# A change to a kernel

A Trainium2 kernel in Tile. Each change is traced through the code before it is run; then its result is given, and at the end why.

## The inputs

From the reference program:

~~~python
kernel_name = 'mk_recurrent_d1_jaxref_r4_863e00'
~~~

The reference program's inputs, by name, type and shape:

~~~text
L0_attn_src: float32 [4, 2048, 256]
L0_attn_Wq: float32 [256, 1024]
L0_attn_bq: float32 [1024]
L0_attn_Wk: float32 [256, 1024]
L0_attn_bk: float32 [1024]
L0_attn_Wv: float32 [256, 1024]
L0_attn_bv: float32 [1024]
L0_attn_Wo: float32 [1024, 256]
L0_attn_bo: float32 [256]
L0_attn_W1: float32 [256, 1024]
L0_attn_b1: float32 [1024]
L0_attn_W2: float32 [1024, 256]
L0_attn_b2: float32 [256]
L0_attn_g1: float32 [256]
L0_attn_be1: float32 [256]
L0_attn_g2: float32 [256]
L0_attn_be2: float32 [256]
L0_ffn_w_gate: float32 [704, 256]
L0_ffn_w_up: float32 [704, 256]
L0_ffn_w_down: float32 [256, 704]
~~~

## The kernel

This version passes the check below.

~~~python
from contextlib import ExitStack, nullcontext
import concourse.bass as bass
import concourse.tile as tile
from concourse import mybir
from concourse.masks import make_identity
from concourse._compat import with_exitstack
F32 = mybir.dt.float32
BF16 = mybir.dt.bfloat16
U16 = mybir.dt.uint16
AF = mybir.ActivationFunctionType
ALU = mybir.AluOpType
AX = mybir.AxisListType
P = 128
LN_EPS = 1e-5
Z_EPS = 1e-6
BLK = 16
@with_exitstack
def linear_attention_gated_by_fp4_ffn(
    ctx: ExitStack,
    tc: tile.TileContext,
    src: bass.AP,
    Wq: bass.AP,
    bq: bass.AP,
    Wk: bass.AP,
    bk: bass.AP,
    Wv: bass.AP,
    bv: bass.AP,
    Wo: bass.AP,
    bo: bass.AP,
    W1: bass.AP,
    b1: bass.AP,
    W2: bass.AP,
    b2: bass.AP,
    g1: bass.AP,
    be1: bass.AP,
    g2: bass.AP,
    be2: bass.AP,
    w_gate: bass.AP,
    w_up: bass.AP,
    w_down: bass.AP,
    out: bass.AP,
):
    nc = tc.nc
    B, S, D = src.shape
    HD = Wq.shape[1]
    DH = 64
    FF = W1.shape[1]
    I = w_gate.shape[0]
    ND = D // P
    NH = HD // P
    NF = FF // P
    NI = -(-I // P)
    TAIL = I - (NI - 1) * P
    IH = I // 2
    TB = 2
    T = TB * P
    NB = S // T
    NBLK = B * NB
    HALF = 512
    NSUB = 2 * NB
    const = ctx.enter_context(tc.tile_pool(name="const", bufs=1))
    batch = ctx.enter_context(tc.tile_pool(name="batch", bufs=2))
    work = ctx.enter_context(tc.tile_pool(name="work", bufs=2))
    small = ctx.enter_context(tc.tile_pool(name="small", bufs=4))
    dram = ctx.enter_context(tc.tile_pool(name="dram", bufs=2 * NB, space=bass.MemoryType.DRAM))
    ps = ctx.enter_context(tc.tile_pool(name="ps", bufs=4, space=bass.MemoryType.PSUM))
    pacc = ctx.enter_context(tc.tile_pool(name="pacc", bufs=2, space=bass.MemoryType.PSUM))
    def mm_tile(name):
        return ps.tile([P, 512], F32, tag="mm", name=name)
    def acc_tile(name, tag="acc"):
        return pacc.tile([P, 512], F32, tag=tag, name=name)
    def rows_of(dst, n):
        b, bi = divmod(n, NB)
        return dst[b, bi * T : (bi + 1) * T, :].rearrange("(p j) d -> p j d", j=TB)
    def mm(*args, **kw):
        return tc.keep_in_program_order(nc.tensor.matmul(*args, **kw))
    def tr(*args, **kw):
        return tc.keep_in_program_order(nc.tensor.transpose(*args, **kw))
    in_order = [True]
    class Ordered:
        def __init__(self, engine):
            self.engine = engine
        def __getattr__(self, name):
            op = getattr(self.engine, name)
            def call(*args, **kw):
                ins = op(*args, **kw)
                return tc.keep_in_program_order(ins) if in_order[0] else ins
            return call
    vector, scalar = Ordered(nc.vector), Ordered(nc.scalar)
    x_k = {}
    def load_x(n):
        x_k[n] = work.tile([P, TB, D], F32, tag="x_k", name=f"x_k_{n}")
        nc.sync.dma_start(x_k[n], rows_of(src, n))
    def load_when(dep, t, v, eng=nc.sync):
        if dep is not None:
            first = t[:1, 0, :1] if len(t.shape) == 3 else t[:1, :1]
            nc.gpsimd.tensor_copy(first, dep[:1, :1])
        eng.dma_start(t, v)
    def as_rows(v):
        return v.rearrange("(o f) -> o f", o=1).to_broadcast([P, v.shape[0]])
    load_x(0)
    wk_sb = const.tile([P, ND, HD], F32, name="wk_sb")
    wk_r = Wk.rearrange("(c p) f -> p c f", p=P)
    bk1 = const.tile([P, HD], F32, name="bk1")
    def load_wk(f, eng):
        fs = slice(f * HALF, (f + 1) * HALF)
        eng.dma_start(wk_sb[:, :, fs], wk_r[:, :, fs])
        eng.dma_start(bk1[:, fs], as_rows(bk[fs]))
    load_wk(0, nc.scalar)
    load_x(1)
    load_wk(1, nc.scalar)
    ident = const.tile([P, P], F32, name="ident")
    make_identity(nc, ident)
    warm = mm_tile("warm")
    for _ in range(24):
        tr(warm[:, :P], ident, ident)
    neg_half = const.tile([P, TB], F32, name="neg_half")
    nc.gpsimd.memset(neg_half, -0.5)
    neg_one = const.tile([P, 1], F32, name="neg_one")
    nc.gpsimd.memset(neg_one, -1.0)
    ones = const.tile([P, P], F32, name="ones")
    nc.gpsimd.memset(ones, 1.0)
    wq_sb = const.tile([P, ND, HD], F32, name="wq_sb")
    w1_sb = const.tile([P, ND, FF], F32, name="w1_sb")
    w2_sb = const.tile([P, NF, D], F32, name="w2_sb")
    row_tiles = {
        name: const.tile([P, 1, D], F32, name=f"{name}_r")
        for name in ("bo", "g1", "shift", "g2", "be2")
    }
    rows = {name: t.to_broadcast([P, TB, D]) for name, t in row_tiles.items()}
    def by_chunks(w):
        return w.rearrange("(c p) f -> p c f", p=P)
    def load_row(name, v, dep):
        load_when(dep, row_tiles[name][:, 0, :], as_rows(v))
    later = {
        0: [lambda dep: load_row("bo", bo, dep)],
        2: [lambda dep: load_when(dep, wq_sb, by_chunks(Wq))],
        3: [lambda dep: load_when(dep, w1_sb, by_chunks(W1))],
        4: [
            lambda dep: load_row("g1", g1, dep),
            lambda dep: load_row("shift", be1, dep),
            lambda dep: load_row("g2", g2, dep),
            lambda dep: load_row("be2", be2, dep),
        ],
        5: [lambda dep: load_when(dep, w2_sb, by_chunks(W2))],
    }
    cols = {}
    def add_b2(dep):
        b2_r = work.tile([P, D], F32, tag="s", name="b2_r", bufs=1)
        load_when(dep, b2_r, as_rows(b2))
        shift = row_tiles["shift"][:, 0, :]
        nc.gpsimd.tensor_tensor(shift, shift, b2_r, ALU.add)
    def small_constants():
        vs = (("bq", bq), ("b1", b1), ("bv", bv), ("g1", g1), ("be1", be1))
        n = sum(v.shape[0] // P for _, v in vs)
        brow = work.tile([n, P], F32, tag="z", name="brow", bufs=1)
        r = 0
        for name, v in vs:
            k = v.shape[0] // P
            nc.sync.dma_start(brow[r : r + k, :], v.rearrange("(c p) -> c p", p=P))
            cols[name] = (r, r + k)
            r += k
        yield
        pb = mm_tile("pb")
        tr(pb[:, :n], brow, ident[:n, :n])
        bcol = const.tile([P, n], F32, name="bcol")
        vector.tensor_copy(bcol, pb[:, :n])
        for name, (lo, hi) in cols.items():
            cols[name] = bcol[:, lo:hi]
        vector.tensor_scalar(cols["bq"], cols["bq"], 1.0, None, ALU.add)
        yield
    low = 1.5 * 2.0**22
    scaled = {}
    def fp4_scale(x, am, name):
        nb = x.shape[1]
        rs = small.tile([P, I // BLK], F32, tag="rs", name=f"rs_{name}")[:, :nb]
        vector.tensor_reduce(am, x, AX.X, ALU.max, apply_absolute_value=True)
        vector.tensor_scalar(am, am, -1.0 / 6.0, -1e-12, ALU.mult, ALU.min)
        vector.reciprocal(rs, am)
        return rs
    def fp4_grid(x, rs, y, out, name, issue=None):
        fp4_rounded(fp4_scaled(x, rs, y, name, issue), y, out)
    def fp4_scaled(x, rs, y, name, issue=None):
        nb = x.shape[1]
        m = work.tile([P, I // BLK, BLK], BF16, tag="ym", name=f"m_{name}")[:, :nb, :]
        vector.scalar_tensor_tensor(
            y, x, 1.0 - 2.0**-24, rs.unsqueeze(2).to_broadcast([P, nb, BLK]), ALU.mult, ALU.mult
        )
        with tc.issue_after(issue) if issue is not None else nullcontext():
            scaled["last"] = scalar.activation(m, y, AF.Abs, scale=2.0**22).ins
        return m
    def fp4_rounded(m, y, out):
        vector.scalar_tensor_tensor(y, m, low, y, ALU.max, ALU.add)
        for dst, lo, hi in out:
            vector.scalar_tensor_tensor(
                dst, m[:, lo:hi, :], low, y[:, lo:hi, :], ALU.max, ALU.subtract
            )
    def blocks(x):
        return x.rearrange("p (k e) -> p k e", e=BLK)
    wgu = const.tile([P, ND, 2 * I], F32, name="wgu")
    wd = const.tile([P, NI, D], F32, name="wd")
    nc.gpsimd.memset(wd[TAIL:, NI - 1, :], 0.0)
    NCH = NI + ND
    XBLK = NI * P // BLK
    grid = const.tile([P, NCH * TB, P], BF16, name="grid")
    scale = const.tile([P, NCH * P // BLK, TB], F32, name="scale")
    nc.gpsimd.memset(scale, 0.0)
    qT = const.tile([P, NCH, T], F32, name="qT")
    grid_h = grid[:, : NI * TB, :].rearrange("p (j c) f -> p j (c f)", j=TB)
    nc.gpsimd.memset(grid_h[:, :, I:], 0.0)
    grid_x = grid[:, NI * TB :, :].rearrange("p (c j) f -> p c j f", j=TB)
    def quantize_weight(w, n, name):
        am = small.tile([P, I // BLK], F32, tag="am", name=f"am_{name}")[:, : n // BLK]
        w3 = blocks(w[:, :n])
        rs = fp4_scale(w3, am, name)
        m = fp4_scaled(w3, rs, w3, name)
        yield
        fp4_rounded(m, w3, [(w3, 0, n // BLK)])
        vector.tensor_tensor(
            w3, w3, am.unsqueeze(2).to_broadcast([P, n // BLK, BLK]), ALU.mult
        )
        yield
    def quantize_gu(ks):
        w = work.tile([P, I], F32, tag="h", name=f"wgu_{ks[0]}")
        for i, k in enumerate(ks):
            lo, hi = k * P, (k + 1) * P
            cs = slice(i * D, (i + 1) * D)
            if hi <= I:
                nc.sync.dma_start(w[:, cs], w_gate[lo:hi, :])
            elif lo >= I:
                nc.sync.dma_start(w[:, cs], w_up[lo - I : hi - I, :])
            else:
                nc.sync.dma_start(w[: I - lo, cs], w_gate[lo:I, :])
                nc.sync.dma_start(w[I - lo :, cs], w_up[: hi - I, :])
        yield from quantize_weight(w, len(ks) * D, f"wgu_{ks[0]}")
        for i, k in enumerate(ks):
            pt = mm_tile(f"pwgu_{k}")
            for c in range(ND):
                lo = i * D + c * P
                tr(pt[:, c * P : (c + 1) * P], w[:, lo : lo + P], ident)
            scalar.copy(
                wgu[:, :, k * P : (k + 1) * P], pt[:, : ND * P].rearrange("p (c k) -> p c k", c=ND)
            )
        yield
    def load_down():
        w = work.tile([P, ND, I], F32, tag="big", name="w_down")
        nc.sync.dma_start(w, w_down.rearrange("(k p) i -> p k i", p=P))
        return w
    def quantize_down(w, k):
        yield from quantize_weight(w[:, k, :], I, f"wd_{k}")
        for i0 in range(0, NI, 4):
            n = min(4, NI - i0)
            pt = mm_tile(f"pwd_{k}_{i0}")
            for i in range(n):
                cols = slice((i0 + i) * P, min((i0 + i + 1) * P, I))
                wide = cols.stop - cols.start
                tr(pt[:wide, i * P : (i + 1) * P], w[:, k, cols], ident)
            for lo, hi, rows_ in ((0, n, P),) if i0 + n < NI else ((0, n - 1, P), (n - 1, n, TAIL)):
                scalar.copy(
                    wd[:rows_, i0 + lo : i0 + hi, k * P : (k + 1) * P],
                    pt[:rows_, lo * P : hi * P].rearrange("p (i t) -> p i t", t=P),
                )
        yield
    def stats(x, name, js=range(TB)):
        j0, j1 = js[0], js[-1] + 1
        mv = small.tile([P, TB, 2], F32, tag="mv", name=f"mv_{name}")
        rstd = small.tile([P, TB], F32, tag="rstd", name=f"rstd_{name}")
        for j in js:
            st = small.tile([P, 6], F32, tag="st", name=f"st_{name}_{j}")
            vector.bn_stats(st, x[:, j, :])
            vector.bn_aggr(mv[:, j, :], st)
        vector.tensor_scalar(rstd[:, j0:j1], mv[:, j0:j1, 1], LN_EPS, None, ALU.add)
        nc.gpsimd.tensor_tensor(rstd[:, j0:j1], rstd[:, j0:j1], neg_half[:, j0:j1], ALU.pow)
        return mv, rstd
    def normalize(dst, x, mv, rstd):
        for j in range(TB):
            vector.tensor_scalar(
                dst[:, j, :], x[:, j, :], mv[:, j, 0:1], rstd[:, j : j + 1],
                ALU.subtract, ALU.mult,
            )
    def transposes(x, name):
        pt = mm_tile(f"pt_{name}").rearrange("p (c t) -> p c t", c=ND)
        for c in range(ND):
            for j in range(TB):
                tr(
                    pt[:, c, j * P : (j + 1) * P], x[:, j, c * P : (c + 1) * P], ident
                )
        return pt
    def apart(x, name, tag, bufs):
        half = x.bitcast(U16).rearrange("p j (c f h) -> p h c j f", c=ND, h=2)
        xp = work.tile([P, 2, ND, TB, P], U16, tag=tag, name=f"apart_{name}", bufs=bufs)
        for h in range(2):
            scalar.copy(xp[:, h], half[:, h])
        xpT = work.tile([P, 2, ND * T], U16, tag="kk", name=f"apartT_{name}", bufs=3)
        nc.sync.dma_start(
            xpT.rearrange("p h (m t) -> p (h m) t", t=P),
            xp.rearrange("p h c j f -> p (h c j f)"),
            transpose=True,
        )
        return xpT
    def together(xT, xpT, issue):
        with tc.issue_after(issue):
            return scalar.copy(xT.bitcast(U16).rearrange("p c (t h) -> p h (c t)", h=2), xpT)
    xn_d, xnT_d = {}, {}
    keys = {}
    def keys_stats(n):
        if n not in x_k:
            load_x(n)
        return stats(x_k[n], f"0_{n}")
    def keys_norm(n, mv, rstd):
        xn = work.tile([P, TB, D], F32, tag="xn_k", name=f"xn_k_0_{n}", bufs=3)
        normalize(xn, x_k.pop(n), mv, rstd)
        xn_d[n] = dram.tile([P, TB, D], F32, tag="xn_d", name=f"xn_d_{n}")
        nc.sync.dma_start(xn_d[n], xn)
        return xn
    def keys_xnT(n, xn):
        xnT = work.tile([P, ND, T], F32, tag="xnT_k", name=f"xnT_k_0_{n}", bufs=3)
        scalar.copy(xnT, transposes(xn, f"k_{n}"))
        store_xnT(n, xnT)
        return xnT
    def store_xnT(n, xnT):
        xnT_d[n] = dram.tile([P, ND, T], F32, tag="xnT_d", name=f"xnT_d_{n}")
        nc.sync.dma_start(xnT_d[n], xnT)
    def keys_in(b, sub):
        f, bi = divmod(sub, NB)
        n = b * NB + bi
        if f == 0:
            keys[b, sub] = [keys_norm(n, *keys_stats(n))]
        else:
            xn = work.tile([P, TB, D], F32, tag="xn_k", name=f"xn_k_1_{n}", bufs=3)
            xnT = work.tile([P, ND, T], F32, tag="xnT_k", name=f"xnT_k_1_{n}", bufs=3)
            keys[b, sub] = [xn, xnT]
            nc.sync.dma_start(xn, xn_d[n])
            nc.sync.dma_start(xnT, xnT_d[n])
    def keys_apart(b, sub):
        f, bi = divmod(sub, NB)
        if f == 0:
            n = b * NB + bi
            keys[b, sub].append(apart(keys[b, sub][0], f"k_{n}", "e", 3))
    def keys_T(b, sub, issue=None):
        f, bi = divmod(sub, NB)
        if f > 0:
            return
        n = b * NB + bi
        xn, *apartT = keys[b, sub]
        xnT = work.tile([P, ND, T], F32, tag="xnT_k", name=f"xnT_k_0_{n}", bufs=3)
        if apartT:
            together(xnT, apartT[0], issue)
        else:
            scalar.copy(xnT, transposes(xn, f"k_{n}"))
        store_xnT(n, xnT)
        keys[b, sub] = [xn, xnT]
    def key_sums(b, f, tag):
        keys[b, "acc", f] = batch.tile([P, HALF], F32, tag="kacc", name=f"kacc_{b}_{f}")
        keys[b, "pxk", f] = [acc_tile(f"pxk_{b}_{f}_{d}", tag) for d in range(ND)]
    def key_product(xnT, f, j, nm):
        fs = slice(f * HALF, (f + 1) * HALF)
        pk = mm_tile(f"pk_{nm}_{j}")
        for c in range(ND):
            mm(
                pk, xnT[:, c, j * P : (j + 1) * P], wk_sb[:, c, fs],
                start=c == 0, stop=c == ND - 1,
            )
        k1 = work.tile([P, HALF], F32, tag="q1", name=f"k1_{nm}_{j}", bufs=3)
        vector.tensor_tensor(k1, pk, bk1[:, fs], ALU.add)
        e = work.tile([P, HALF], F32, tag="e", name=f"ek_{nm}_{j}", bufs=3)
        keys["exp"] = scalar.activation(e, k1, AF.Exp, bias=neg_one).ins
        return k1, e
    def key_elu(b, f, k1, e, nm, first):
        kacc = keys[b, "acc", f]
        kk = work.tile([P, HALF], F32, tag="kk", name=f"kk_{nm}", bufs=3)
        ins = vector.scalar_tensor_tensor(kk, e, 1.0, k1, ALU.min, ALU.max)
        if first:
            nc.gpsimd.tensor_copy(kacc, kk)
        else:
            nc.gpsimd.tensor_tensor(kacc, kacc, kk, ALU.add)
        return kk, ins.ins
    def key_xk(b, f, xn, j, kk, first, last):
        for d in range(ND):
            mm(keys[b, "pxk", f][d], xn[:, j, d * P : (d + 1) * P], kk, start=first, stop=last)
    def keys_k(b, sub):
        f, bi = divmod(sub, NB)
        xn, xnT = keys[b, sub]
        if bi == 0:
            key_sums(b, f, "pxk")
        kks = []
        for j in range(TB):
            nm = f"{b}_{sub}"
            kk, ins = key_elu(
                b, f, *key_product(xnT, f, j, nm), f"{nm}_{j}", bi == 0 and j == 0
            )
            kks.append(kk)
        keys[b, sub].append(kks)
        return ins
    def keys_xk(b, sub):
        f, bi = divmod(sub, NB)
        xn, _, kks = keys.pop((b, sub))
        for j in range(TB):
            key_xk(b, f, xn, j, kks[j], bi == 0 and j == 0, bi == NB - 1 and j == TB - 1)
    kh, m_sb = {}, {}
    def m_of_half(b, f, dep=None, ahead=False):
        nm = f"{b}_{f}"
        fs = slice(f * HALF, (f + 1) * HALF)
        wv = batch.tile([P, ND, HALF], F32, tag="wv", name=f"wv_{nm}", bufs=1)
        load_when(dep, wv, by_chunks(Wv)[:, :, fs])
        wo = batch.tile([P, 4, D], F32, tag="wo", name=f"wo_{nm}", bufs=1)
        load_when(dep, wo, by_chunks(Wo)[:, 4 * f : 4 * f + 4, :])
        if ahead:
            yield
        if f == 0:
            kh[b] = batch.tile([P, NH, 32], F32, tag="kh", name=f"kh_{b}")
            nc.gpsimd.memset(kh[b], 0.0)
        m = m_sb[b, f] = batch.tile([P, 4, D], F32, tag="m", name=f"m_{nm}", bufs=3)
        kacc = keys.pop((b, "acc", f))
        pxk = keys.pop((b, "pxk", f))
        xk = batch.tile([P, ND, HALF], F32, tag="xk", name=f"xk_{nm}", bufs=1)
        for d in range(ND):
            scalar.copy(xk[:, d, :], pxk[d])
        pks = mm_tile(f"pks_{nm}")
        mm(pks[:1, :], ones[:, 0:1], kacc, start=True, stop=True)
        krow = work.tile([P, HALF], F32, tag="x1T", name=f"krow_{nm}", bufs=1)[:1, :]
        scalar.copy(krow, pks[:1, :])
        k_d = dram.tile([1, HALF], F32, tag="k_d", name=f"k_d_{nm}", bufs=2)
        nc.sync.dma_start(k_d, krow)
        yield
        ksum = work.tile([P, 4, P], F32, tag="ksum", name=f"ksum_{nm}", bufs=1)
        nc.sync.dma_start(
            ksum, k_d.rearrange("o (c f) -> o c f", c=4).to_broadcast([P, 4, P])
        )
        own = work.tile([P, 4, P], F32, tag="kv", name=f"own_{nm}", bufs=1)
        kcol = small.tile([P, 4], F32, tag="kcol", name=f"kcol_{nm}")
        vector.tensor_tensor(own, ksum, ident.unsqueeze(1).to_broadcast([P, 4, P]), ALU.mult)
        vector.tensor_reduce(kcol, own, AX.X, ALU.add)
        for i in range(2):
            hs = slice(i * DH, (i + 1) * DH)
            r0 = 2 * f + i
            vector.tensor_copy(kh[b][hs, 4 * f : 4 * f + 4, r0], kcol[hs, :])
        yield
        pkv = mm_tile(f"pkv_{nm}")[:, : 4 * DH].rearrange("p (c f) -> p c f", c=4)
        kv = work.tile([P, 4, P], F32, tag="kv", name=f"kv_{nm}", bufs=1)
        nc.gpsimd.memset(kv, 0.0)
        for ci in range(4):
            for d in range(ND):
                for h in range(2):
                    cs = slice(ci * P + h * DH, ci * P + (h + 1) * DH)
                    mm(
                        pkv[h * DH : (h + 1) * DH, ci, :], wv[:, d, cs], xk[:, d, cs],
                        start=d == 0, stop=d == ND - 1,
                    )
        for ci in range(4):
            for h in range(2):
                hs = slice(h * DH, (h + 1) * DH)
                c = 4 * f + ci
                vector.scalar_tensor_tensor(
                    kv[hs, ci, hs], ksum[hs, ci, hs], cols["bv"][hs, c : c + 1],
                    pkv[hs, ci, :], ALU.mult, ALU.add,
                )
        yield
        for c2 in range(2):
            pm = mm_tile(f"pm_{nm}_{c2}").rearrange("p (c d) -> p c d", c=2)
            for ci in range(2):
                mm(
                    pm[:, ci, :], kv[:, 2 * c2 + ci, :], wo[:, 2 * c2 + ci, :],
                    start=True, stop=True,
                )
            scalar.copy(m[:, 2 * c2 : 2 * c2 + 2, :], pm)
        yield
    blk = {n: {} for n in range(NBLK)}
    def load_xn(n):
        blk[n]["xn"] = work.tile([P, TB, D], F32, tag="xn", name=f"xn_{n}", bufs=2)
        nc.sync.dma_start(blk[n]["xn"], xn_d[n])
    def load_xnT(n):
        blk[n]["xnT"] = work.tile([P, ND, T], F32, tag="xnT", name=f"xnT_{n}", bufs=1)
        nc.sync.dma_start(blk[n]["xnT"], xnT_d[n])
    def scales_x(n):
        x3 = blocks(blk[n]["xn"].rearrange("p j d -> p (j d)"))
        blk[n]["rs_x"] = fp4_scale(x3, scale[:, XBLK:, :].rearrange("p k j -> p j k"), f"x_{n}")
    def grid_of_x(n, issue=None):
        xn = blk[n]["xn"]
        y = work.tile([P, TB * D // BLK, BLK], F32, tag="y", name=f"y_{n}", bufs=1)
        per_j = D // BLK
        out = [
            (
                grid_x[:, :, j, :].rearrange("p c (k e) -> p c k e", e=BLK),
                j * per_j, (j + 1) * per_j,
            )
            for j in range(TB)
        ]
        fp4_grid(
            blocks(xn.rearrange("p j d -> p (j d)")), blk[n].pop("rs_x"), y, out, f"x_{n}", issue
        )
        nc.gpsimd.tensor_tensor(xn, xn, rows["bo"], ALU.add)
    def scales_h(n, j):
        blk[n]["rs_h", j] = fp4_scale(blocks(blk[n]["h"][j]), scale[:, : I // BLK, j], f"h_{n}_{j}")
    def grid_of_h(n, j, issue=None):
        h3 = blocks(blk[n]["h"][j])
        fp4_grid(
            h3, blk[n].pop(("rs_h", j)), h3, [(blocks(grid_h[:, j, :I]), 0, I // BLK)],
            f"h_{n}_{j}", issue,
        )
    gridT = {}
    def chunks_of(h, x):
        return slice(0 if h else NI, NCH if x else NI)
    def spread_scales(n, h, x):
        cs = chunks_of(h, x)
        wide = cs.stop - cs.start
        ptT = mm_tile(f"pscale_{n}")[:, :P]
        tr(ptT, scale.rearrange("p k j -> p (k j)"), ident)
        sT = work.tile([P, P], F32, tag="scaleT", name=f"scaleT_{n}", bufs=1)
        scalar.copy(sT, ptT)
        s_d = dram.tile([P, P], F32, tag="scale_d", name=f"scale_d_{n}", bufs=2)
        nc.sync.dma_start(s_d, sT)
        by_block = s_d.rearrange("(c k j) t -> k c (j t)", c=NCH, j=TB)
        for k in range(P // BLK):
            nc.sync.dma_start(
                qT[k * BLK : (k + 1) * BLK, cs, :],
                by_block[k : k + 1, cs, :].to_broadcast([BLK, wide, T]),
            )
    def grid_T(n, lo, hi):
        if n not in gridT:
            gridT[n] = work.tile([P, NCH * TB, P], BF16, tag="gridT", name=f"gridT_{n}", bufs=1)
        nc.sync.dma_start(
            gridT[n][:, lo:hi, :], grid[:, lo:hi, :].rearrange("p m f -> p (m f)"), transpose=True
        )
    def quantized_x(n):
        qx = qT[:, NI:, :]
        t = gridT[n][:, NI * TB :, :].rearrange("p (c j) t -> p c (j t)", j=TB)
        return vector.tensor_tensor(qx, qx, t, ALU.mult)
    def quantized_h(n, j):
        qh = qT[:, :NI, j * P : (j + 1) * P]
        return vector.tensor_tensor(qh, qh, gridT[n][:, j * NI : (j + 1) * NI, :], ALU.mult)
    def fold_into_w1():
        pb1 = mm_tile("pb1")
        for c in range(NF):
            for d in range(ND):
                mm(
                    pb1[:, c : c + 1], w1_sb[:, d, c * P : (c + 1) * P], cols["be1"][:, d : d + 1],
                    start=d == 0, stop=d == ND - 1,
                )
        vector.tensor_tensor(cols["b1"], cols["b1"], pb1[:, :NF], ALU.add)
        for d in range(ND):
            nc.gpsimd.tensor_scalar(
                w1_sb[:, d, :], w1_sb[:, d, :], cols["g1"][:, d : d + 1], None, ALU.mult
            )
    def gate_up(n):
        blk[n]["h"] = []
        for j in range(TB):
            h = work.tile([P, I], F32, tag="h", name=f"h_{n}_{j}")
            blk[n]["h"].append(h)
            for i in range(2):
                halves = []
                for part in range(2):
                    pg = mm_tile(f"pg_{n}_{j}_{i}_{part}")[:, :IH]
                    lo = part * I + i * IH
                    for c in range(ND):
                        mm(
                            pg, qT[:, NI + c, j * P : (j + 1) * P], wgu[:, c, lo : lo + IH],
                            start=c == 0, stop=c == ND - 1,
                        )
                    halves.append(pg)
                    if part == 0:
                        yield
                hh = h[:, i * IH : (i + 1) * IH]
                scalar.activation(hh, halves[0], AF.Silu)
                ins = vector.tensor_tensor(hh, hh, halves[1], ALU.mult)
                if (j, i) == (1, 0):
                    blk[n]["late"] = ins.ins
                yield
    def down(n, j):
        if j == 0:
            blk[n]["pd"] = acc_tile(f"pd_{n}").rearrange("p (j d) -> p j d", j=TB)
        pd = blk[n]["pd"]
        for i in range(NI):
            mm(
                pd[:, j, :], qT[:, i, j * P : (j + 1) * P], wd[:, i, :], start=i == 0, stop=i == NI - 1
            )
        if j < TB - 1:
            return
        g = work.tile([P, TB, D], F32, tag="g", name=f"g_{n}")
        scalar.activation(g, pd, AF.Silu)
        o = work.tile([P, TB, D], F32, tag="o", name=f"o_{n}")
        x = work.tile([P, TB, D], F32, tag="x", name=f"x_{n}", bufs=1)
        nc.sync.dma_start(x, rows_of(src, n))
        nc.gpsimd.tensor_tensor(o, g, rows["be2"], ALU.mult)
        nc.gpsimd.tensor_tensor(o, o, x, ALU.add)
        nc.gpsimd.tensor_tensor(g, g, rows["g2"], ALU.mult)
        blk[n]["g"], blk[n]["o"] = g, o
    def q_of(n):
        xnT = blk[n].pop("xnT")
        zq = work.tile([P, NH, T], F32, tag="big", name=f"zq_{n}")
        blk[n]["zq"] = zq
        for cc in range(0, NH, 2):
            pq = mm_tile(f"pq_{n}_{cc}").rearrange("p (c t) -> p c t", c=2)
            q1 = work.tile([P, 2, T], F32, tag="q1", name=f"q1_{n}_{cc}", bufs=3)
            e = work.tile([P, 2, T], F32, tag="e", name=f"e_{n}_{cc}", bufs=3)
            for ci in range(2):
                c = cc + ci
                for d in range(ND):
                    mm(
                        pq[:, ci, :], wq_sb[:, d, c * P : (c + 1) * P], xnT[:, d, :],
                        start=d == 0, stop=d == ND - 1,
                    )
            for ci in range(2):
                c = cc + ci
                scalar.activation(
                    q1[:, ci, :], pq[:, ci, :], AF.Identity, bias=cols["bq"][:, c : c + 1]
                )
            blk[n]["exp"] = scalar.activation(e, q1, AF.Exp, bias=neg_one).ins
            vector.scalar_tensor_tensor(zq[:, cc : cc + 2, :], e, 1.0, q1, ALU.min, ALU.max)
        if n + 1 < NBLK:
            load_xnT(n + 1)
    def sums(n, issue=None):
        zq = blk[n]["zq"]
        khb = kh[n // NB]
        pz = mm_tile(f"pz_{n}")[:, :T]
        for c in range(NH):
            qs = slice(32 * (c % 4), 32 * (c % 4) + 32)
            mm(pz[qs], khb[:, c, :], zq[:, c, :], start=c < 4, stop=c >= 4)
        z = work.tile([P, T], F32, tag="z", name=f"z_{n}", bufs=1)
        with tc.issue_after(issue) if issue is not None else nullcontext():
            vector.tensor_scalar(z, pz, Z_EPS, None, ALU.add)
        ins = vector.reciprocal(z, z)
        z_d = dram.tile([P, T], F32, tag="z_d", name=f"z_d_{n}", bufs=2)
        nc.sync.dma_start(z_d, z)
        zb = blk[n]["zb"] = work.tile([P, NH, T], F32, tag="zb", name=f"zb_{n}", bufs=1)
        by_row = z_d.rearrange("(q r) t -> r q t", q=4)
        for g in range(2):
            for i in range(2):
                nc.sync.dma_start(
                    zb[i * DH : (i + 1) * DH, 4 * g : 4 * g + 4, :],
                    by_row[2 * g + i : 2 * g + i + 1].to_broadcast([DH, 4, T]),
                )
        return ins
    def qz(n):
        zq, zb = blk[n]["zq"], blk[n].pop("zb")
        for g in range(2):
            cs = slice(4 * g, 4 * g + 4)
            vector.tensor_tensor(zq[:, cs, :], zq[:, cs, :], zb[:, cs, :], ALU.mult)
    def attention(n):
        zq = blk[n].pop("zq")
        m = [m_sb[n // NB, f] for f in range(2)]
        pa = acc_tile(f"pa_{n}").rearrange("p (j d) -> p j d", j=TB)
        for j in range(TB):
            for c in range(NH):
                mm(
                    pa[:, j, :], zq[:, c, j * P : (j + 1) * P], m[c // 4][:, c % 4, :],
                    start=c == 0, stop=c == NH - 1,
                )
        x1 = work.tile([P, TB, D], F32, tag="x1", name=f"x1_{n}")
        vector.tensor_tensor(x1, blk[n].pop("xn"), pa, ALU.add)
        mv, rstd = stats(x1, f"1_{n}")
        normalize(x1, x1, mv, rstd)
        blk[n]["x1"] = x1
    def x1_T(n, by_dma, issue=None):
        x1T = blk[n]["x1T"] = work.tile([P, ND, T], F32, tag="x1T", name=f"x1T_{n}", bufs=1)
        x1 = blk[n]["x1"]
        if by_dma:
            together(x1T, blk[n].pop("apart"), issue)
        else:
            scalar.copy(x1T, transposes(x1, f"x1_{n}"))
        nc.gpsimd.tensor_tensor(x1, x1, rows["g1"], ALU.mult)
        nc.gpsimd.tensor_tensor(x1, x1, rows["shift"], ALU.add)
    def ffn_1(n, chunks=range(NF)):
        x1T = blk[n]["x1T"]
        if "hT" not in blk[n]:
            blk[n]["hT"] = work.tile([P, NF, T], F32, tag="big", name=f"hT_{n}")
        hT = blk[n]["hT"]
        for cc in chunks[::2]:
            pf = mm_tile(f"pf_{n}_{cc}").rearrange("p (c t) -> p c t", c=2)
            for ci in range(2):
                c = cc + ci
                for d in range(ND):
                    mm(
                        pf[:, ci, :], w1_sb[:, d, c * P : (c + 1) * P], x1T[:, d, :],
                        start=d == 0, stop=d == ND - 1,
                    )
            for ci in range(2):
                c = cc + ci
                ins = scalar.activation(
                    hT[:, c, :], pf[:, ci, :], AF.Gelu, bias=cols["b1"][:, c : c + 1]
                )
        blk[n]["gelu"] = ins.ins
    def ffn_2(n, j, chunks=range(NF)):
        if "py" not in blk[n]:
            blk[n]["py"] = acc_tile(f"py_{n}").rearrange("p (j d) -> p j d", j=TB)
        py, hT = blk[n]["py"], blk[n]["hT"]
        for c in chunks:
            mm(
                py[:, j, :], hT[:, c, j * P : (j + 1) * P], w2_sb[:, c, :],
                start=c == 0, stop=c == NF - 1,
            )
    def output(n, js=range(TB)):
        j0, j1 = js[0], js[-1] + 1
        g, o, x1, py = (blk[n][k] for k in ("g", "o", "x1", "py"))
        s = work.tile([P, TB, D], F32, tag="s", name=f"s_{n}_{j0}", bufs=1)
        vector.tensor_tensor(s[:, j0:j1, :], x1[:, j0:j1, :], py[:, j0:j1, :], ALU.add)
        mv, rstd = stats(s, f"2_{n}_{j0}", js)
        for j in js:
            vector.scalar_tensor_tensor(
                s[:, j, :], s[:, j, :], mv[:, j, 0:1], g[:, j, :], ALU.subtract, ALU.mult
            )
        for j in js:
            vector.scalar_tensor_tensor(
                o[:, j, :], s[:, j, :], rstd[:, j : j + 1], o[:, j, :], ALU.mult, ALU.add
            )
        nc.sync.dma_start(rows_of(out, n)[:, j0:j1, :], o[:, j0:j1, :])
    def step(gen, times=1):
        for _ in range(times):
            next(gen, None)
    gate = gate_up(0)
    constants = small_constants()
    xn = keys_norm(0, *keys_stats(0))
    for f in range(2):
        fs = slice(f * HALF, (f + 1) * HALF)
        nc.gpsimd.tensor_scalar(bk1[:, fs], bk1[:, fs], 1.0, None, ALU.add)
        key_sums(0, f, ("pxk", "acc")[f])
    xnT = keys_xnT(0, xn)
    ready = weight = iter(())
    for n in range(NB):
        more = n + 1 < NB
        tiles = [(f, j) for f in range(2) for j in range(TB)]
        k, kk = {}, {}
        def product(i):
            k[i] = key_product(xnT, *tiles[i], f"0_{n}_{tiles[i][0]}")
        def elu(i):
            f, j = tiles[i]
            kk[i], _ = key_elu(0, f, *k[i], f"0_{n}_{f}_{j}", n == 0 and j == 0)
        def onto_xn(i):
            f, j = tiles[i]
            key_xk(0, f, xn, j, kk[i], n == 0 and j == 0, not more and j == TB - 1)
        product(0)
        if more:
            st = keys_stats(n + 1)
        product(1)
        elu(0)
        product(2)
        dep = kk[0]
        elu(1)
        if more:
            xn_next = keys_norm(n + 1, *st)
        elu(2)
        onto_xn(0)
        product(3)
        if 2 * n < 2 * I // P:
            weight = quantize_gu(range(2 * n, min(2 * n + 2, 2 * I // P)))
        step(weight)
        for load in later.get(n, ()):
            load(dep)
        onto_xn(1)
        step(ready)
        if n < 2:
            step(constants)
        onto_xn(2)
        elu(3)
        if not more:
            quantized_x(-1)
        if more:
            xnT = keys_xnT(n + 1, xn_next)
        step(weight)
        onto_xn(3)
        ready = weight
        if n == 5:
            add_b2(dep)
            w_down_sb = load_down()
        if n == 5:
            fold_into_w1()
        if n == 6:
            load_xn(0)
            scales_x(0)
            spread_scales(-1, False, True)
            grid_of_x(0)
            grid_T(-1, NI * TB, NCH * TB)
            m_0 = m_of_half(0, 0, dep, ahead=True)
            step(m_0)
        if more:
            xn = xn_next
    load_xn(1)
    load_xnT(0)
    down_0, down_1 = (quantize_down(w_down_sb, k) for k in range(ND))
    step(down_0)
    step(gate, 2)
    step(m_0)
    step(down_0)
    step(gate, 2)
    step(m_0)
    step(down_0)
    scales_x(1)
    step(gate)
    step(m_0)
    step(gate)
    scales_h(0, 0)
    m_half = m_of_half(0, 1)
    step(m_half)
    step(gate, 9)
    step(m_0)
    scales_h(0, 1)
    in_order[0] = False
    step(down_1)
    for sub in range(2):
        keys_in(1, sub)
    spread_scales(0, True, True)
    step(down_1)
    for j in range(TB):
        grid_of_h(0, j)
    grid_of_x(1)
    grid_T(0, 0, NCH * TB)
    last = NBLK - 1
    for n in range(NBLK):
        b, bi = divmod(n, NB)
        subs = (2 * bi, 2 * bi + 1) if b + 1 < B else ()
        more = n + 1 < NBLK, n + 2 < NBLK
        if n < last:
            gate = gate_up(n + 1)
        step(m_half)
        if subs:
            if n == 0:
                for sub in subs:
                    keys_T(b + 1, sub)
            q_of(n)
            step(down_1)
            kk_ins = keys_k(b + 1, subs[0])
            with tc.issue_after(kk_ins):
                ins = quantized_x(n)
            with tc.issue_after(sums(n, ins.ins).ins):
                for j in range(TB):
                    quantized_h(n, j)
            if n > 0:
                keys_T(b + 1, subs[1], keys["exp"])
            step(m_half)
            keys_xk(b + 1, subs[0])
            step(gate, 9)
            step(m_half)
            for j in range(TB):
                down(n, j)
        elif n < last:
            quantized_h(n, 0)
            quantized_x(n)
            quantized_h(n, 1)
            down(n, 0)
            sums(n)
            step(m_half)
            step(gate, 9)
            step(m_half)
            down(n, 1)
        else:
            for j in range(TB):
                quantized_h(n, j)
                down(n, j)
        with tc.issue_after(blk[n + 1]["late"]) if n < last else nullcontext():
            qz(n)
        before = 0
        if n == 0:
            keys_k(b + 1, subs[1])
        if not subs:
            before = NF // 4 if n < last else NF // 2
            ffn_2(n - 1, 0, range(before))
        attention(n)
        if n < last:
            blk[n]["apart"] = apart(blk[n]["x1"], f"x1_{n}", "x1p", 1)
        if n + 2 < NBLK:
            load_xn(n + 2)
        if subs and n > 0:
            keys_k(b + 1, subs[1])
        if n > 0:
            ffn_2(n - 1, 0, range(before, NF))
            ffn_2(n - 1, 1, range(NF // 2))
        if subs:
            keys_xk(b + 1, subs[1])
            if subs[1] % NB == NB - 1:
                m_half = m_of_half(b + 1, subs[1] // NB)
                step(m_half)
        bn, bin_ = divmod(n + 1, NB)
        next_subs = (2 * bin_, 2 * bin_ + 1) if bn + 1 < B else ()
        for sub in next_subs if n > 0 else ():
            keys_in(bn + 1, sub)
        if more[0]:
            for j in range(TB):
                scales_h(n + 1, j)
            if more[1]:
                scales_x(n + 2)
        for sub in next_subs if n == 0 else ():
            keys_in(bn + 1, sub)
        for sub in next_subs:
            keys_apart(bn + 1, sub)
        half_way = NF // 2 if subs else 3 * NF // 4
        if n > 0:
            ffn_2(n - 1, 1, range(NF // 2, half_way))
        if more[0]:
            spread_scales(n + 1, *more)
        if n > 0:
            ffn_2(n - 1, 1, range(half_way, NF))
        if more[0]:
            grid_of_h(n + 1, 0)
            grid_T(n + 1, 0, NI)
            grid_of_h(n + 1, 1)
            if more[1]:
                grid_of_x(n + 2)
            grid_T(n + 1, NI, (NCH if more[1] else NI) * TB)
        x1_T(n, n < last, scaled["last"])
        if n < last and (n + 1) // NB == B - 1:
            q_of(n + 1)
        if n > 0:
            output(n - 1)
        if n + 1 == last:
            ffn_1(n, range(NF // 2))
            sums(last)
            ffn_1(n, range(NF // 2, NF))
        else:
            ffn_1(n)
        for sub in next_subs[:1]:
            keys_T(bn + 1, sub, blk[n]["gelu"])
    for j in range(TB):
        ffn_2(last, j)
        output(last, [j])
_INS = [
    "L0_attn_src",
    "L0_attn_Wq", "L0_attn_bq", "L0_attn_Wk", "L0_attn_bk", "L0_attn_Wv", "L0_attn_bv",
    "L0_attn_Wo", "L0_attn_bo", "L0_attn_W1", "L0_attn_b1", "L0_attn_W2", "L0_attn_b2",
    "L0_attn_g1", "L0_attn_be1", "L0_attn_g2", "L0_attn_be2",
    "L0_ffn_w_gate", "L0_ffn_w_up", "L0_ffn_w_down",
]
_OUTS = [((4, 2048, 256), "float32")]
def kernel(**inputs):
    import numpy as _np
    import concourse.bacc as _bacc
    import concourse.tile as _tile
    from concourse import mybir as _mybir
    from concourse.bass_utils import run_bass_kernel_spmd as _run
    nc = _bacc.Bacc("TRN2", target_bir_lowering=False, num_devices=1)
    arrays, args = {}, []
    for name in _INS:
        a = _np.ascontiguousarray(inputs[name])
        arrays[f"in_{name}_dram"] = a
        args.append(nc.dram_tensor(f"in_{name}_dram", a.shape, _mybir.dt.from_np(a.dtype), kind="ExternalInput").ap())
    for i, (shape, dtype) in enumerate(_OUTS):
        dt = _mybir.dt.from_np(_np.dtype(dtype))
        args.append(nc.dram_tensor(f"out_{i}_dram", shape, dt, kind="ExternalOutput").ap())
    with _tile.TileContext(nc) as tc:
        linear_attention_gated_by_fp4_ffn(tc, *args)
    r = _run(nc, [arrays], core_ids=[0])
    got = tuple(r.results[0][f"out_{i}_dram"] for i in range(len(_OUTS)))
    return got[0]
~~~

## The check

Each version is built for the chip and then run in the instruction-level simulator with its race detector on. The run must end, and the outputs must be finite and agree with the reference within bounds. A version can fail by a data race, a semaphore race, a deadlock, NaN or inf, wrong values, a read of memory that it has not written, or a refusal by the build. The simulator fills memory that was never written with NaN and refuses most reads of bytes that still belong to an earlier tile. Tile gives a tile its slot at its first write; tiles of one tag take their slots in the order in which the code first writes them, while other ready work may be reordered; a deadlock over slots is found when the kernel is built.

## Change 1, to the kernel above

~~~diff
--- before.py
+++ after.py
@@ -418,7 +418,7 @@
             scalar.copy(xk[:, d, :], pxk[d])
         pks = mm_tile(f"pks_{nm}")
         mm(pks[:1, :], ones[:, 0:1], kacc, start=True, stop=True)
-        krow = work.tile([P, HALF], F32, tag="x1T", name=f"krow_{nm}", bufs=1)[:1, :]
+        krow = work.tile([P, HALF], F32, tag="kv", name=f"krow_{nm}", bufs=1)[:1, :]
         scalar.copy(krow, pks[:1, :])
         k_d = dram.tile([1, HALF], F32, tag="k_d", name=f"k_d_{nm}", bufs=2)
         nc.sync.dma_start(k_d, krow)
@@ -762,8 +762,6 @@
         if n == 5:
             add_b2(dep)
             w_down_sb = load_down()
-        if n == 5:
-            fold_into_w1()
         if n == 6:
             load_xn(0)
             scales_x(0)
@@ -798,6 +796,7 @@
     step(down_1)
     for sub in range(2):
         keys_in(1, sub)
+    fold_into_w1()
     spread_scales(0, True, True)
     step(down_1)
     for j in range(TB):
@@ -855,7 +854,8 @@
             before = NF // 4 if n < last else NF // 2
             ffn_2(n - 1, 0, range(before))
         attention(n)
-        if n < last:
+        by_dma = 0 < n < last
+        if by_dma:
             blk[n]["apart"] = apart(blk[n]["x1"], f"x1_{n}", "x1p", 1)
         if n + 2 < NBLK:
             load_xn(n + 2)
@@ -896,7 +896,7 @@
             if more[1]:
                 grid_of_x(n + 2)
             grid_T(n + 1, NI, (NCH if more[1] else NI) * TB)
-        x1_T(n, n < last, scaled["last"])
+        x1_T(n, by_dma, scaled["last"])
         if n < last and (n + 1) // NB == B - 1:
             q_of(n + 1)
         if n > 0:
~~~

### Trace

1. The diff, hunk by hunk.
   - `krow` in `m_of_half` moves from tag "x1T" to tag "kv" (both `bufs=1`); shape [P, 512] F32, 2 KiB a partition, of which row 0 is used.
   - `fold_into_w1()` leaves the n == 5 trip of the key loop.
   - It reappears after the `keys_in(1, sub)` loop and before `spread_scales(0, True, True)`; it touches `pb1` (tag "mm"), `w1_sb`, `cols["b1"]`, `cols["be1"]`, `cols["g1"]`.
   - `by_dma = 0 < n < last` replaces `n < last` for `apart`; tags "x1p" and "kk" are affected at n = 0.
   - `x1_T(n, by_dma, ...)`: at n = 0 it uses PE transposes through an "mm" tile.

2. Sizes: B=4, S=2048, D=256, T=256, NB=8, NBLK=32, last=31. The tag "kv" already holds `own` and `kv`, each [P, 4, P] F32 = 2 KiB. `krow` is also 2 KiB, so the slot does not grow. "x1T" still holds [P, 2, 256] F32 = 2 KiB, so that slot stays the same.

3. Order on tag "kv" within one generator: `krow` (written by `scalar.copy(krow, pks[:1, :])`), `own`, `kv`. `krow` is last read by `dma_start(k_d, krow)`. `own` is first written by `vector.tensor_tensor(own, ksum, ident...)`, where `ksum` is loaded from `k_d`. The slot wait therefore points the same way as the data. `own` is read by `tensor_reduce(kcol, ...)`, then `kv` takes its first write from the memset. No cycle arises inside one generator.

4. Do two generators interleave on "kv"? In the prologue `m_0` is (0,0) and `m_half` is (0,1). With `ahead=True`, `m_0` has yields after the loads, after `k_d`, after `kh`, after `kv`, and after `pm`. Step at n == 6: loads. The next step: krow(0,0). The next: own(0,0). The third, after `scales_x(1)`: kv(0,0) is allocated, set and filled by `pkv`.
   Then `m_half = m_of_half(0, 1)` and `step(m_half)` run before `step(gate, 9)` and the last `step(m_0)`. That first `m_half` step reaches `scalar.copy(krow, pks[:1, :])`, so krow(0,1) is first written while kv(0,0) is still to be read by the `pm` matmuls in the last `step(m_0)`.

5. Is kv(0,0) still needed? The final part of `m_0` is `mm(pm[:, ci, :], kv[:, 2 * c2 + ci, :], wo[...])`. It stands after krow(0,1) in code order. With `bufs=1`, krow(0,1) must wait for the release of kv(0,0), which depends on those matmuls.
   Does something make those matmuls wait for krow(0,1)? `scalar` is `Ordered`, and `in_order[0]` is still True here, as `in_order[0] = False` follows `scales_h(0, 1)`. So `scalar.copy(krow(0,1))` is pinned ahead of later scalar instructions. `step(gate, 9)` yields no scalar work if the generator has ended: it has 12 yields (2 × 2 × 3 minus the part 1 yields = 8), and 2+2+1+1 = 6 were taken, so two remain, with `scalar.activation(hh, halves[0], AF.Silu)` pinned behind krow. Those `pg` tiles occupy "mm" slots.

6. Correction to the yield count: each (j, i) yields once after part 0 and once at its end, so 4 × 2 = 8 in all; six are used, and (1,1) remains. It uses two `pg` tiles, then `pm` c2=0 and c2=1 follow. With four "mm" slots, the live tile `pks_0_1` is read by krow(0,1) and holds one; `pg` part 0 and part 1 of (1,1) hold two, their Silu pinned behind krow(0,1). `pm_0_0_0` takes the fourth. Its evacuation `scalar.copy(m[...], pm)` is pinned behind krow too, so `pm_0_0_1` has no slot until `pks`, `pg` or `pm_0_0_0` is released, and all wait for krow(0,1).
   krow(0,1) waits for kv(0,0), which needs the `pm_0_0_1` matmuls. That is a closed cycle, independent even of the slot order.

7. Do other generators avoid it? `wo` is also `bufs=1` with wo(0,1) issued in the same early step, before the `pm` matmuls read wo(0,0). That load is an unpinned DMA on the sync queue with nothing in krow's chain behind it; in the unchanged version krow(0,1) sat on "x1T" and was free. So the early `step(m_half)` was harmless there.

8. Remaining places. `fold_into_w1` now precedes `x1_T(0)` and `ffn_1(0)`, the first readers of `w1_sb` and `cols["b1"]`; `w1_sb` was loaded at n == 3, `cols` set by `constants` at n = 0 and 1. Its `add_b2` order on "shift" is unaffected. `by_dma` at n = 0: `x1_T` falls to `transposes`, with no `apart` pop; both sites use the same variable. Tags "x1p" and "kk" lose one allocation each, consistently.

9. Weighing: the only fault found is the slot cycle on "kv", met when the kernel is scheduled, on every schedule because scalar order is pinned. The forecast is a deadlock found by the build.

Verdict before the run: it deadlocks (chance of passing: 6 in 100).

### Result

The version deadlocked.

~~~text
DeadlockException: Deadlock detected!
Tile kh_2_5545 (needed by I-5546, InstMemset from kernel.py::412) is waiting for a slot of tag 'kh' of pool 'batch' (bufs=2); all of that tag's slots are held by kh_0_952, kh_1_2575.
Tile x_1_1733 (needed by I-1734, InstDMACopy from kernel.py::583) is waiting for a slot of tag 'x' of pool 'work' (bufs=1); all of that tag's slots are held by x_0_1389.
Tile xnT_1_1242 (needed by I-1243, InstDMACopy from kernel.py::474) is waiting for a slot of tag 'xnT' of pool 'work' (bufs=1); all of that tag's slots are held by xnT_0_933.
Tile xn_2_1447 (needed by I-1448, InstDMACopy from kernel.py::471) is waiting for a slot of tag 'xn' of pool 'work' (bufs=2); all of that tag's slots are held by xn_0_846, xn_1_931.
Tile wo_0_1_1040 (needed by I-1041, InstDMACopy from kernel.py::98) is waiting for a slot of tag 'wo' of pool 'batch' (bufs=1); all of that tag's slots are held by wo_0_0_879.
Tile x_k_12_1815 (needed by I-1816, InstDMACopy from kernel.py::93) is waiting for a slot of tag 'x_k' of pool 'work' (bufs=2); all of that tag's slots are held by x_k_10_1465, x_k_11_1482.
Tile wv_1_0_2571 (needed by I-2572, InstDMACopy from kernel.py::98) is waiting for a slot of tag 'wv' of pool 'batch' (bufs=1); all of that tag's slots are held by wv_0_1_1038.
Tile krow_0_1_1048 (needed by I-1049, InstTensorCopy from kernel.py::86) is waiting for a slot of tag 'kv' of pool 'work' (bufs=1); all of that tag's slots are held by kv_0_0_1003.
Tile pm_0_0_1_1064 (needed by I-1065, InstMatmult from kernel.py::76) is waiting for a slot of tag 'mm' of pool 'ps' (bufs=4); all of that tag's slots are held by pg_0_1_1_0_1052, pg_0_1_1_1_1055, pks_0_1_1046, pm_0_0_0_1060.
If the tiles on a line above must be live at the same time, raise bufs= for their tag or give some of them another tag.
  line 938, in kernel: with _tile.TileContext(nc) as tc:
~~~

## Trying a fix

Step 6 found this cycle: the message shows krow_0_1_1048 waiting on kv_0_0_1003, while pm_0_0_1_1064 waits on tag 'mm', filled by two pg tiles, pks_0_1_1046 and pm_0_0_0_1060. Tag "ksum" keeps krow off "x1T"; step(m_0) has already issued ksum(0,0)'s last readers.

~~~diff
--- before.py
+++ after.py
@@ -419,5 +419,5 @@
         pks = mm_tile(f"pks_{nm}")
         mm(pks[:1, :], ones[:, 0:1], kacc, start=True, stop=True)
-        krow = work.tile([P, HALF], F32, tag="kv", name=f"krow_{nm}", bufs=1)[:1, :]
+        krow = work.tile([P, HALF], F32, tag="ksum", name=f"krow_{nm}", bufs=1)[:1, :]
         scalar.copy(krow, pks[:1, :])
         k_d = dram.tile([1, HALF], F32, tag="k_d", name=f"k_d_{nm}", bufs=2)
~~~

krow(0,1) now waits only for ksum(0,0), whose readers, the own product and the kv sums, precede it in code. ksum(0,1) waits for krow's store to k_d, which its data needs anyway. Both tiles take 2 KiB, so no space is added. Later generators do not overlap. The remaining risk is a second fault in the delayed fold_into_w1 or the transposes at n = 0, hidden by the deadlock; none is visible. Chance of passing: 90 in 100.

The patched version passed the check.

The run confirms that the cycle is gone with tag "ksum"; the patched version was not run on a chip. The patch cures the fault and keeps `krow` off "x1T". It adds an ordering: krow(0,1) now follows the last reads of ksum(0,0), a wait "x1T" did not impose. Placing `step(m_half)` after the last `step(m_0)` is another place to mend, which was not run here.

## Why change 1 failed

The deciding rule is in the check and the message: a first write on a full tag waits until a slot is released. `Ordered` adds the second half, since it keeps ScalarE in program order until `in_order[0] = False`.

Before the change, tag "x1T" protected `krow`: none of its earlier holders depended on the last `step(m_0)`. The other lines of the message are likely consequences.

On a chip. The build stops while the instructions are being ordered, so no program exists and nothing reaches a chip.

The trace in hindsight. The verdict before the run was right. Steps 4 and 6 decided it, and the message confirms the four "mm" holders.

Step 5 is false in "it has 12 yields": `gate_up` yields 2 × 2 × 2 = 8 times. Six were taken and two remain, as step 6 states.

The phrase "independent even of the slot order" in step 6 must not be read as independent of the slot count: the cycle closes only because all four "mm" slots are taken. With a free fifth slot, pm_0_0_1 could be written, its matmuls would end the use of kv_0_0, and krow_0_1 could follow.

Step 8 is false in "the first readers of `w1_sb` and `cols["b1"]`" as far as `x1_T(0)` goes; it reads neither, and only `ffn_1(0)` does.

Step 7 holds on `wo`: the message shows wo_0_1 waiting for wo_0_0, but the patched version keeps `wo` at one slot with the same early step, so that wait alone is no deadlock.

To carry over. When a tile moves to another tag, list the first writes of that tag in code order, across any generators that interleave. Then check whether the last readers of the tile whose slot it must take wait for the new tile's write, be it through data, program order or the slots of another tag. Here they did so through the "mm" slots and the program order of ScalarE.
